# A change to a kernel

A Trainium2 kernel in Tile for eight cores. Each change is traced through the code before it is run; then its result is given, and at the end why.

## The inputs

From the reference program:

~~~python
kernel_name = 'mk_macaron_d1_jaxref_r8_c410d8'
~~~

The reference program's inputs, by name, type and shape, before any split over the cores:

~~~text
L0_attn_x: bfloat16 [4, 1024, 256]
L0_attn_Wr: bfloat16 [256, 256]
L0_attn_Wk: bfloat16 [256, 256]
L0_attn_Wv: bfloat16 [256, 256]
L0_attn_Wo: bfloat16 [256, 256]
L0_attn_decay: bfloat16 [256]
L0_attn_gn_weight: bfloat16 [256]
L0_attn_gn_bias: bfloat16 [256]
L0_ffn_router_w: bfloat16 [64, 256]
L0_ffn_gate_up_proj: bfloat16 [64, 128, 256]
L0_ffn_down_proj: bfloat16 [64, 256, 64]
L0_ffn_shared_gate_w: bfloat16 [64, 256]
L0_ffn_shared_up_w: bfloat16 [64, 256]
L0_ffn_shared_down_w: bfloat16 [256, 64]
L0_ffn_shared_expert_gate_w: bfloat16 [1, 256]
~~~

## The kernel

This version passes the check below. Lines that stand in the diff are not repeated here, as marked.

~~~python
# ... lines 1 to 28 stand in the diff
    x_in = ins["L0_attn_x"]
# ... lines 30 to 36 stand in the diff
        tc.sbuf_pool(name="work", bufs=1) as wk,
        tc.sbuf_pool(name="rot", bufs=3) as rot,
        tc.psum_pool(name="pgu", bufs=2) as pgu,
# ... lines 40 to 154 stand in the diff
                        hT[:, k, t * 128 : (t + 1) * 128],
                        rwT[:, k, :],
# ... lines 157 to 380 stand in the diff
~~~

## The check

Each version is built for the chip and then run in the instruction-level simulator with its race detector on. The run must end, and the outputs must be finite and agree with the reference within bounds. A version can fail by a data race, a semaphore race, a deadlock, NaN or inf, wrong values, a read of memory that it has not written, or a refusal by the build. The simulator fills memory that was never written with NaN and refuses most reads of bytes that still belong to an earlier tile. Tile gives a tile its slot at its first write; tiles of one tag take their slots in the order in which the code first writes them, while other ready work may be reordered; a deadlock over slots is found when the kernel is built.

## Change 1, to the kernel above

~~~diff
--- before.py
+++ after.py
@@ -1,28 +1,28 @@
-import math
 import numpy as np
 import concourse.bass as bass
 from concourse import mybir
 from concourse.masks import make_identity
 BF = mybir.dt.bfloat16
 F32 = mybir.dt.float32
-I32 = mybir.dt.int32
 ALU = mybir.AluOpType
 ACT = mybir.ActivationFunctionType
 AX = mybir.AxisListType
 GROUPS = [list(range(8))]
 NE = 64
-NPAIR = 32
+NP = 32
+NU = 17
+NT = 256
 def input_shard_spec():
-    return {"L0_attn_x": (("core_a", "core_b"), "hbm", None)}
+    return {"L0_attn_x": ("core_a", ("core_b", "hbm"), None)}
 def _core_table():
-    t = np.zeros((8, 128, 17), np.float32)
+    t = np.zeros((8, 128, 36), np.float32)
     for c in range(8):
-        half = c % 2
-        t[c, :, 0] = 512.0 * half
-        if half:
-            t[c, :, 1 + c - 1] = 1.0
-        t[c, :, 9 + (c // 2) * 2] = 1.0
-        t[c, :, 9 + (c // 2) * 2 + 1] = 1.0
+        g, q = c // 4, c % 4
+        t[c, :, q] = 1.0
+        for j in range(4):
+            if j < q:
+                t[c, :, 4 + 8 * (q - 1 - j) + 4 * g + j] = 1.0
+            t[c, :, 28 + 4 * g + j] = 1.0
     return t
 def kernel(tc, ins, outs):
     nc = tc.nc
@@ -30,7 +30,6 @@
     gu = ins["L0_ffn_gate_up_proj"]
     dn = ins["L0_ffn_down_proj"]
     out = outs[0]
-    pid = nc.sync.partition_id()
     table = nc.inline_tensor(_core_table(), name="core_table")
     with (
         tc.sbuf_pool(name="cst", bufs=1) as cst,
@@ -40,115 +39,79 @@
         tc.psum_pool(name="py", bufs=1) as py,
         tc.psum_pool(name="pm", bufs=2) as pm,
     ):
-        xb = wk.tile([128, 4, 256], BF, name="xb")
-        nc.sync.dma_start(out=xb[:], in_=x_in[0].rearrange("(t p) d -> p t d", p=128))
+        xb = [wk.tile([128, 2, 256], BF, name="xb%d" % s) for s in range(2)]
+        dnat = cst.tile([128, NP + 1, 256], BF, name="dnat")
+        wT = cst.tile([128, 2, NE * 128], BF, name="wT")
+        swT = cst.tile([128, 2, 2, 64], BF, name="swT")
+        swt = [cst.tile([128, 2, 64], BF, name="swt%d" % i) for i in range(2)]
+        rwt = cst.tile([128, 2, 64], BF, name="rwt")
         rwT = cst.tile([128, 2, 65], BF, name="rwT")
-        rwt = cst.tile([128, 2, 64], BF, name="rwt")
+        segw = cst.tile([128, 2], BF, name="segw")
+        gwb = cst.tile([128, 3, 2], BF, name="gwb")
+        ctab = cst.tile([128, 36], F32, name="ctab")
+        guv = gu[:, :, :].rearrange("e i h -> (e i) h")
+        def load_x(s):
+            nc.sync.dma_start(out=xb[s][:], in_=x_in[s].rearrange("(t p) d -> p t d", p=128))
+        def load_dn(c):
+            nc.sync.dma_start(
+                out=dnat[:, 4 * c : 4 * c + 4, :],
+                in_=dn[8 * c : 8 * c + 8, :, :].rearrange("(j e) (r q) i -> (e r) j (q i)", e=2, q=4),
+            )
+        def load_gu(c):
+            nc.sync.dma_start_transpose(out=wT[:, :, c * 512 : (c + 1) * 512], in_=guv[c * 512 : (c + 1) * 512, :])
+        load_x(0)
+        load_dn(0)
+        load_gu(0)
         nc.sync.dma_start_transpose(out=rwt[:], in_=ins["L0_ffn_router_w"][:, :])
-        segw = cst.tile([128, 2], BF, name="segw")
         nc.scalar.dma_start(
             out=segw[:], in_=ins["L0_ffn_shared_expert_gate_w"][0, :].rearrange("(k p) -> p k", p=128)
         )
-        gwb = cst.tile([128, 3, 2], BF, name="gwb")
-        for i, nm in enumerate(("L0_attn_gn_weight", "L0_attn_gn_bias", "L0_attn_decay")):
-            nc.scalar.dma_start(out=gwb[:, i, :], in_=ins[nm][:].rearrange("(k p) -> p k", p=128))
-        ctab = cst.tile([128, 17], F32, name="ctab")
-        nc.sync.dma_start(out=ctab[:], in_=table[bass.ds(pid, 1), :, :].rearrange("o p k -> (o p) k"))
-        dnat = cst.tile([128, NE, 128], BF, name="dnat")
-        sdnat = cst.tile([128, 128], BF, name="sdnat")
-        wT = cst.tile([128, 2, NE * 128], BF, name="wT")
-        swg = cst.tile([128, 2, 64], BF, name="swg")
-        swu = cst.tile([128, 2, 64], BF, name="swu")
-        guv = gu[:, :, :].rearrange("e i h -> (e i) h")
-        dnv = dn[:, :, :].rearrange("e (r q) i -> r e (q i)", q=2)
-        wav = {}
-        NCH = 16
-        for c in range(NCH):
-            n = NE * 128 // NCH
-            nc.sync.dma_start_transpose(out=wT[:, :, c * n : (c + 1) * n], in_=guv[c * n : (c + 1) * n, :])
-            ne = NE // NCH
-            nc.scalar.dma_start(out=dnat[:, c * ne : (c + 1) * ne, :], in_=dnv[:, c * ne : (c + 1) * ne, :])
-        nc.sync.dma_start_transpose(out=swg[:], in_=ins["L0_ffn_shared_gate_w"][:, :])
-        nc.sync.dma_start_transpose(out=swu[:], in_=ins["L0_ffn_shared_up_w"][:, :])
-        nc.scalar.dma_start(
-            out=sdnat[:], in_=ins["L0_ffn_shared_down_w"][:, :].rearrange("(r q) i -> r (q i)", q=2)
-        )
-        for nm in ("Wk", "Wv", "Wr", "Wo"):
-            wav[nm] = cst.tile([128, 2, 256], BF, name="a" + nm)
-            nc.sync.dma_start_transpose(out=wav[nm][:], in_=ins["L0_attn_" + nm][:, :])
+        load_gu(1)
+        load_dn(1)
+        load_gu(2)
+        load_gu(3)
         ident = cst.tile([128, 128], BF, name="ident")
         make_identity(nc, ident[:])
-        nc.vector.tensor_copy(rwT[:, :, 0:64], rwt[:])
-        nc.vector.tensor_copy(rwT[:, :, 64:65], segw[:].unsqueeze(2))
-        ones_bf = cst.tile([128, 128], BF, name="ones_bf")
-        nc.vector.memset(ones_bf[:], 1.0)
         mhalf = cst.tile([128, 4], F32, name="mhalf")
         nc.vector.memset(mhalf[:], -0.5)
-        onesN = cst.tile([128, 128], F32, name="onesN")
-        nc.vector.memset(onesN[:], 1.0 / (1024.0 * 256.0))
-        gwf = cst.tile([128, 3, 2], F32, name="gwf")
-        nc.vector.tensor_copy(gwf[:], gwb[:])
-        wdT = cst.tile([128, NPAIR, 256], BF, name="wdT")
-        sdT = cst.tile([64, 256], BF, name="sdT")
+        wdT = cst.tile([128, NP + 1, 256], BF, name="wdT")
         def down_T(j):
-            pt = pm.tile([128, 2, 128], BF, name="ptd", tag="m")
-            for q in range(2):
+            pt = pm.tile([128, 4, 64], F32, name="ptd", tag="m")
+            for q in range(4):
                 for e in range(2):
-                    nc.tensor.transpose(
-                        pt[e * 64 : (e + 1) * 64, q, :], dnat[:, 2 * j + e, q * 64 : (q + 1) * 64], ident[:]
+                    nc.tensor.matmul(
+                        pt[e * 64 : (e + 1) * 64, q, :],
+                        dnat[:, j, q * 64 : (q + 1) * 64],
+                        ident[:, e * 64 : (e + 1) * 64],
+                        start=True,
+                        stop=True,
                     )
-            nc.scalar.copy(wdT[:, j, :].rearrange("p (r q) -> p q r", q=2), pt[:])
-        def sdown_T():
-            pt = pm.tile([64, 2, 128], BF, name="pts", tag="m")
-            for q in range(2):
-                nc.tensor.transpose(pt[:, q, :], sdnat[:, q * 64 : (q + 1) * 64], ident[:])
-            nc.scalar.copy(sdT[:].rearrange("p (r q) -> p q r", q=2), pt[:])
-        dd = cst.tile([128, 2], F32, name="dd")
-        nc.scalar.activation(dd[:], gwf[:, 2, :], ACT.Tanh, scale=0.5)
-        nc.vector.tensor_scalar(dd[:], dd[:], 0.5, 0.5, ALU.mult, ALU.add)
-        nc.vector.tensor_scalar_max(dd[:], dd[:], 1e-7)
-        ld = cst.tile([128, 2], F32, name="ld")
-        nc.scalar.activation(ld[:], dd[:], ACT.Ln)
-        ti = cst.tile([128, 512], I32, name="ti")
-        nc.gpsimd.iota(ti[:], pattern=[[1, 512]], base=0, channel_multiplier=0)
-        tf = cst.tile([128, 512], F32, name="tf")
-        nc.gpsimd.tensor_copy(tf[:], ti[:])
-        cb = cst.tile([128, 2], F32, name="cb")
-        nc.vector.tensor_scalar(cb[:], ld[:], ctab[:, 0:1], math.log(1e10), ALU.mult, ALU.add)
-        ctb = cst.tile([128, 2, 512], BF, name="ctb")
-        pw = cst.tile([128, 2, 512], F32, name="pw")
-        for d in range(2):
-            nc.scalar.activation(pw[:, d, :], tf[:], ACT.Exp, scale=ld[:, d : d + 1], bias=cb[:, d : d + 1])
-            nc.vector.tensor_scalar_min(ctb[:, d, :], pw[:, d, :], 1.0)
-        for d in range(2):
-            nc.scalar.activation(pw[:, d, :], tf[:], ACT.Exp, scale=ld[:, d : d + 1], bias=ld[:, d : d + 1])
+            nc.scalar.copy(wdT[:, j, :].rearrange("p (r q) -> p q r", q=4), pt[:])
         def layernorm_T(src, tag):
-            st = wk.tile([128, 4, 6], F32, name="st" + tag)
-            mv = wk.tile([128, 4, 2], F32, name="mv" + tag)
-            rs = wk.tile([128, 4], F32, name="rs" + tag)
-            hb = wk.tile([128, 4, 256], BF, name="hb", tag="hb")
-            hT = wk.tile([128, 2, 512], BF, name="hT" + tag)
-            for t in range(4):
+            st = wk.tile([128, 2, 6], F32, name="st" + tag)
+            mv = wk.tile([128, 2, 2], F32, name="mv" + tag)
+            rs = wk.tile([128, 2], F32, name="rs" + tag)
+            hb = wk.tile([128, 2, 256], BF, name="hb" + tag)
+            hT = wk.tile([128, 2, NT], BF, name="hT" + tag)
+            for t in range(2):
                 nc.vector.bn_stats(st[:, t, :], src[:, t, :])
                 nc.vector.bn_aggr(mv[:, t, :], st[:, t, :])
             nc.vector.tensor_scalar_add(rs[:], mv[:, :, 1], 1e-5)
-            nc.gpsimd.tensor_tensor(rs[:], rs[:], mhalf[:], ALU.pow)
-            for t in range(4):
+            nc.gpsimd.tensor_tensor(rs[:], rs[:], mhalf[:, 0:2], ALU.pow)
+            pt = pm.tile([128, 2, NT], BF, name="ptl", tag="m")
+            for t in range(2):
                 nc.vector.tensor_scalar(
                     hb[:, t, :], src[:, t, :], mv[:, t, 0:1], rs[:, t : t + 1], ALU.subtract, ALU.mult
                 )
-            pt = pm.tile([128, 2, 512], BF, name="ptl", tag="m")
-            for t in range(4):
                 for k in range(2):
                     nc.tensor.transpose(
                         pt[:, k, t * 128 : (t + 1) * 128], hb[:, t, k * 128 : (k + 1) * 128], ident[:]
                     )
-            for k in range(2):
-                nc.scalar.copy(hT[:, k, :], pt[:, k, :])
+            nc.scalar.copy(hT[:], pt[:])
             return hT
-        def router(hT, tag):
-            lg = pm.tile([128, 4, 65], F32, name="lg", tag="m")
-            for t in range(4):
+        def router(hT, s, tag):
+            lg = pm.tile([128, 2, 65], F32, name="lg", tag="m")
+            for t in range(2):
                 for k in range(2):
                     nc.tensor.matmul(
                         lg[:, t, :],
@@ -157,224 +120,339 @@
                         start=(k == 0),
                         stop=(k == 1),
                     )
-            l = wk.tile([128, 4, 65], F32, name="l" + tag)
-            nc.vector.tensor_copy(l[:], lg[:])
-            m8 = wk.tile([128, 4, 8], F32, name="m8" + tag)
-            for t in range(4):
-                nc.vector.max(m8[:, t, :], l[:, t, 0:64])
-            e = wk.tile([128, 4, 64], F32, name="e" + tag)
-            nc.vector.tensor_tensor(e[:], l[:, :, 0:64], m8[:, :, 0:1].to_broadcast([128, 4, 64]), ALU.subtract)
-            nc.scalar.activation(e[:], e[:], ACT.Exp)
-            mk = wk.tile([128, 4, 64], F32, name="mk" + tag)
-            nc.vector.tensor_tensor(mk[:], l[:, :, 0:64], m8[:, :, 7:8].to_broadcast([128, 4, 64]), ALU.is_ge)
-            nc.vector.tensor_mul(mk[:], mk[:], e[:])
-            sm = wk.tile([128, 4], F32, name="sm" + tag)
-            nc.vector.tensor_reduce(sm[:], mk[:], AX.X, ALU.add)
-            nc.vector.tensor_scalar_mul(sm[:], sm[:], 2.0)
+            m8 = wk.tile([128, 2, 8], F32, name="m8" + tag)
+            nm = wk.tile([128, 2], F32, name="nm" + tag)
+            th = wk.tile([128, 2, 65], F32, name="th" + tag)
+            b = wk.tile([128, 2, 64], F32, name="b" + tag)
+            e = wk.tile([128, 2, 64], F32, name="e" + tag)
+            sm = wk.tile([128, 2], F32, name="sm" + tag)
+            cm = wk.tile([128, 2, 65], BF, name="cm" + tag)
+            for t in range(2):
+                nc.vector.max(m8[:, t, :], lg[:, t, 0:64])
+            nc.vector.tensor_scalar_mul(nm[:], m8[:, :, 0], -0.5)
+            for t in range(2):
+                nc.scalar.activation(th[:, t, 0:64], lg[:, t, 0:64], ACT.Tanh, scale=0.5, bias=nm[:, t : t + 1])
+            nc.scalar.activation(th[:, :, 64], lg[:, :, 64], ACT.Tanh, scale=0.5)
+            nc.vector.tensor_scalar(b[:], th[:, :, 0:64], -1.0, 1.0, ALU.mult, ALU.add)
+            nc.vector.reciprocal(b[:], b[:])
+            nc.vector.scalar_tensor_tensor(e[:], th[:, :, 0:64], 1.0, b[:], ALU.add, ALU.mult)
+            for t in range(2):
+                nc.vector.scalar_tensor_tensor(
+                    e[:, t, :],
+                    lg[:, t, 0:64],
+                    m8[:, t, 7:8],
+                    e[:, t, :],
+                    ALU.is_ge,
+                    ALU.mult,
+                    accum_out=sm[:, t : t + 1],
+                )
             nc.vector.reciprocal(sm[:], sm[:])
-            cm = wk.tile([128, 4, 65], BF, name="cm" + tag)
-            nc.vector.tensor_mul(cm[:, :, 0:64], mk[:], sm[:].unsqueeze(2).to_broadcast([128, 4, 64]))
-            th = wk.tile([128, 4], F32, name="th" + tag)
-            nc.scalar.activation(th[:], l[:, :, 64], ACT.Tanh, scale=0.5)
-            nc.vector.tensor_scalar(cm[:, :, 64], th[:], 0.25, 0.25, ALU.mult, ALU.add)
-            ct = pm.tile([65, 512], BF, name="ct", tag="m")
-            for t in range(4):
+            for t in range(2):
+                nc.vector.tensor_scalar(cm[:, t, 0:64], e[:, t, :], sm[:, t : t + 1], 0.5, ALU.mult, ALU.mult)
+            nc.vector.tensor_scalar(cm[:, :, 64], th[:, :, 64], 0.25, 0.25, ALU.mult, ALU.add)
+            ct = pm.tile([65, NT], BF, name="ct", tag="m")
+            for t in range(2):
                 nc.tensor.transpose(ct[:, t * 128 : (t + 1) * 128], cm[:, t, :], ident[:])
-            cT = wk.tile([65, 512], BF, name="cT" + tag)
+            cT = wk.tile([65, NT], BF, name="cT" + tag)
             nc.vector.tensor_copy(cT[:], ct[:])
-            dr = nc.dram_tensor("comb" + tag, [65, 512], BF)
+            dr = nc.dram_tensor("comb" + tag, [65, NT], BF)
             nc.sync.dma_start(out=dr[:, :], in_=cT[:])
-            wb = wk.tile([128, NPAIR + 1, 512], BF, name="wb", tag="wb")
+            wb = wk.tile([128, NP, NT], BF, name="wb%d" % s, tag="wb%d" % s)
+            wbs = wk.tile([128, 128], BF, name="wbs%d" % s, tag="wbs%d" % s)
             v = dr[0:64, :].rearrange("(j h) t -> h j t", h=2)
-            for c in range(4):
+            for c in range(2):
                 for h in range(2):
                     nc.sync.dma_start(
-                        out=wb[h * 64 : (h + 1) * 64, c * 8 : (c + 1) * 8, :],
-                        in_=v[h, c * 8 : (c + 1) * 8, :].unsqueeze(0).to_broadcast([64, 8, 512]),
+                        out=wb[h * 64 : (h + 1) * 64, c * 16 : (c + 1) * 16, :],
+                        in_=v[h, c * 16 : (c + 1) * 16, :].unsqueeze(0).to_broadcast([64, 16, NT]),
                     )
-            nc.sync.dma_start(out=wb[0:64, NPAIR, :], in_=dr[64:65, :].to_broadcast([64, 512]))
-            return wb
-        LAG = 4
-        def ffn(hT, wb, tag, prep):
-            yp = [py.tile([128, 2, 256], F32, name="yp%d" % i, tag="y%d" % i) for i in range(2)]
+            for h in range(2):
+                nc.sync.dma_start(
+                    out=wbs[h * 64 : (h + 1) * 64, :],
+                    in_=dr[64:65, h * 128 : (h + 1) * 128].to_broadcast([64, 128]),
+                )
+            return wb, wbs
+        def ffn(hT, wbt, s, lag, prep=None, pool_every=0):
+            wb, wbs = wbt
+            y = py.tile([128, 2, 256], F32, name="y%d" % s, tag="y%d" % s)
             hs = {}
-            def gate_up(j):
-                M = 128 if j < NPAIR else 64
-                g = pgu.tile([128, 512], F32, name="g", tag="g")
-                u = pgu.tile([128, 512], F32, name="u", tag="u")
-                for dst, off, sw in ((g, 0, swg), (u, 64, swu)):
-                    for k in range(2):
-                        if j < NPAIR:
-                            for e in range(2):
-                                c0 = (2 * j + e) * 128 + off
+            def up(i):
+                if i < NP // 2:
+                    g = pgu.tile([128, 2, NT], F32, name="g", tag="g")
+                    u = pgu.tile([128, 2, NT], F32, name="u", tag="u")
+                    for p in range(2):
+                        for dst, off in ((g, 0), (u, 64)):
+                            for k in range(2):
+                                for e in range(2):
+                                    c0 = (4 * i + 2 * p + e) * 128 + off
+                                    nc.tensor.matmul(
+                                        dst[e * 64 : (e + 1) * 64, p, :],
+                                        wT[:, k, c0 : c0 + 64],
+                                        hT[:, k, :],
+                                        start=(k == 0),
+                                        stop=(k == 1),
+                                    )
+                    w = wb[:, 2 * i : 2 * i + 2, :]
+                    shp = [128, 2, NT]
+                else:
+                    g = pgu.tile([128, 128], F32, name="gs", tag="g")
+                    u = pgu.tile([128, 128], F32, name="us", tag="u")
+                    for z, dst in enumerate((g, u)):
+                        for k in range(2):
+                            for h in range(2):
                                 nc.tensor.matmul(
-                                    dst[e * 64 : (e + 1) * 64, :],
-                                    wT[:, k, c0 : c0 + 64],
-                                    hT[:, k, :],
+                                    dst[h * 64 : (h + 1) * 64, :],
+                                    swt[z][:, k, :],
+                                    hT[:, k, h * 128 : (h + 1) * 128],
                                     start=(k == 0),
                                     stop=(k == 1),
                                 )
-                        else:
-                            nc.tensor.matmul(dst[0:64, :], sw[:, k, :], hT[:, k, :], start=(k == 0), stop=(k == 1))
-                s = rot.tile([128, 512], BF, name="s", tag="s")
-                nc.scalar.activation(s[0:M, :], g[0:M, :], ACT.Silu)
-                a = rot.tile([128, 512], BF, name="a", tag="a", bufs=LAG + 3)
-                nc.vector.tensor_mul(a[0:M, :], s[0:M, :], u[0:M, :])
-                hh = rot.tile([128, 512], BF, name="hh", tag="hh", bufs=LAG + 3)
-                nc.vector.tensor_mul(hh[0:M, :], a[0:M, :], wb[0:M, j, :])
-                hs[j] = hh
-            def down(j):
-                M = 128 if j < NPAIR else 64
-                rhs = wdT[:, j, :] if j < NPAIR else sdT[:]
-                hh = hs.pop(j)
-                for t in range(4):
-                    nc.tensor.matmul(
-                        yp[t // 2][:, t % 2, :],
-                        hh[0:M, t * 128 : (t + 1) * 128],
-                        rhs,
-                        start=(j == 0 and t % 2 == 0),
-                        stop=(j == NPAIR),
-                        skip_group_check=True,
-                    )
-            for j in range(NPAIR + 1 + LAG):
-                if j <= NPAIR:
-                    gate_up(j)
-                    if prep:
-                        if j < NPAIR:
-                            down_T(j)
-                        else:
-                            sdown_T()
-                if j >= LAG:
-                    down(j - LAG)
-            return yp
-        hT1 = layernorm_T(xb, "1")
-        wb1 = router(hT1, "1")
-        y1 = ffn(hT1, wb1, "1", True)
-        x2 = wk.tile([128, 4, 256], F32, name="x2")
-        for t in range(4):
-            nc.vector.tensor_add(x2[:, t, :], xb[:, t, :], y1[t // 2][:, t % 2, :])
-        hT2 = layernorm_T(x2, "2")
+                    w = wbs[:]
+                    shp = [128, 128]
+                sl = rot.tile(shp, BF, name="s", tag="s")
+                nc.scalar.activation(sl[:], g[:], ACT.Silu)
+                a = rot.tile(shp, BF, name="a", tag="a", bufs=14)
+                nc.vector.tensor_mul(a[:], sl[:], u[:])
+                eng = nc.gpsimd if pool_every and i % pool_every == pool_every - 1 else nc.vector
+                eng.tensor_mul(a[:], a[:], w)
+                hs[i] = a
+            def down(i):
+                a = hs.pop(i)
+                if i < NP // 2:
+                    for p in range(2):
+                        for t in range(2):
+                            nc.tensor.matmul(
+                                y[:, t, :],
+                                a[:, p, t * 128 : (t + 1) * 128],
+                                wdT[:, 2 * i + p, :],
+                                start=(i == 0 and p == 0 and t == 0),
+                                stop=False,
+                                skip_group_check=True,
+                            )
+                else:
+                    for t in range(2):
+                        nc.tensor.matmul(
+                            y[:, t, :],
+                            a[t * 64 : (t + 1) * 64, :],
+                            wdT[t * 64 : (t + 1) * 64, NP, :],
+                            start=False,
+                            stop=True,
+                            skip_group_check=True,
+                        )
+            for i in range(NU + lag):
+                if prep is not None:
+                    prep(i)
+                if i < NU:
+                    up(i)
+                if i >= lag:
+                    down(i - lag)
+            return y
+        hT1A = layernorm_T(xb[0], "1A")
+        nc.gpsimd.tensor_copy(rwT[:, :, 0:64], rwt[:])
+        nc.gpsimd.tensor_copy(rwT[:, :, 64:65], segw[:].unsqueeze(2))
+        wb1A = router(hT1A, 0, "1A")
+        wav = {}
+        for c in range(1, 8):
+            if c > 1:
+                load_dn(c)
+            if 2 * c + 1 > 3:
+                load_gu(2 * c)
+                load_gu(2 * c + 1)
+            if c == 2:
+                load_x(1)
+        nc.sync.dma_start_transpose(out=swt[0][:], in_=ins["L0_ffn_shared_gate_w"][:, :])
+        nc.sync.dma_start_transpose(out=swt[1][:], in_=ins["L0_ffn_shared_up_w"][:, :])
+        for h in range(2):
+            nc.sync.dma_start(
+                out=dnat[h * 64 : (h + 1) * 64, NP, :],
+                in_=ins["L0_ffn_shared_down_w"][:, :].rearrange("(r q) i -> r (q i)", q=4),
+            )
+        for nm in ("Wk", "Wv", "Wr", "Wo"):
+            wav[nm] = cst.tile([128, 2, 256], BF, name="a" + nm)
+            nc.sync.dma_start_transpose(out=wav[nm][:], in_=ins["L0_attn_" + nm][:, :])
+        for i, nm in enumerate(("L0_attn_gn_weight", "L0_attn_gn_bias", "L0_attn_decay")):
+            nc.sync.dma_start(out=gwb[:, i, :], in_=ins[nm][:].rearrange("(k p) -> p k", p=128))
+        pid = nc.gpsimd.partition_id()
+        nc.gpsimd.dma_start(out=ctab[:], in_=table[bass.ds(pid, 1), :, :].rearrange("o p k -> (o p) k"))
+        def prep(i):
+            for j in (2 * i, 2 * i + 1):
+                if j <= NP:
+                    down_T(j)
+        y1A = ffn(hT1A, wb1A, 0, 9, prep=prep)
+        ones_bf = cst.tile([128, 128], BF, name="ones_bf")
+        nc.gpsimd.memset(ones_bf[:], 1.0)
+        onesN = cst.tile([128, 128], F32, name="onesN")
+        nc.gpsimd.memset(onesN[:], 1.0 / (1024.0 * 256.0))
+        zer = cst.tile([128, NT], F32, name="zer")
+        nc.gpsimd.memset(zer[:], 0.0)
+        gwf = cst.tile([128, 3, 2], F32, name="gwf")
+        nc.vector.tensor_copy(gwf[:], gwb[:])
+        dd = cst.tile([128, 2], F32, name="dd")
+        nc.scalar.activation(dd[:], gwf[:, 2, :], ACT.Tanh, scale=0.5)
+        nc.vector.tensor_scalar(dd[:], dd[:], 0.5, 0.5, ALU.mult, ALU.add)
+        nc.vector.tensor_scalar_max(dd[:], dd[:], 1e-7)
+        pw = cst.tile([128, 2, NT], F32, name="pw")
+        ctb = cst.tile([128, 2, NT], F32, name="ctb")
+        P = cst.tile([128, 2, 4], F32, name="P")
+        cf = cst.tile([128, 2, 8], F32, name="cf")
+        pt_ = cst.tile([128, 2, 8], F32, name="pt_")
+        F = cst.tile([128, 2], F32, name="F")
+        for d in range(2):
+            nc.vector.tensor_tensor_scan(
+                pw[:, d, :], dd[:, d : d + 1].to_broadcast([128, NT]), zer[:], 1.0, ALU.mult, ALU.add
+            )
+        nc.gpsimd.memset(P[:], 1.0)
+        nc.gpsimd.tensor_copy(P[:, :, 1], pw[:, :, NT - 1])
+        for i in (2, 3):
+            nc.gpsimd.tensor_mul(P[:, :, i], P[:, :, i - 1], P[:, :, 1])
+        nc.gpsimd.tensor_mul(pt_[:, :, 0:4], P[:], ctab[:, 0:4].unsqueeze(1).to_broadcast([128, 2, 4]))
+        nc.vector.tensor_reduce(F[:], pt_[:, :, 0:4], AX.X, ALU.add)
+        nc.vector.tensor_scalar_mul(F[:], F[:], 1e10)
+        for d in range(2):
+            nc.gpsimd.tensor_scalar_mul(cf[:, d, :], ctab[:, 4:12], P[:, d, 0:1])
+            for i in (1, 2):
+                nc.gpsimd.tensor_scalar_mul(pt_[:, d, :], ctab[:, 4 + 8 * i : 12 + 8 * i], P[:, d, i : i + 1])
+                nc.gpsimd.tensor_add(cf[:, d, :], cf[:, d, :], pt_[:, d, :])
+        for d in range(2):
+            nc.vector.tensor_scalar(ctb[:, d, 0:1], F[:, d : d + 1], 1.0, None, ALU.min)
+            nc.vector.tensor_scalar(
+                ctb[:, d, 1:NT], pw[:, d, 0 : NT - 1], F[:, d : d + 1], 1.0, ALU.mult, ALU.min
+            )
         WoTg = cst.tile([128, 2, 256], BF, name="WoTg")
-        for k in range(2):
-            nc.vector.tensor_scalar_mul(WoTg[:, k, :], wav["Wo"][:, k, :], gwf[:, 0, k : k + 1])
         gbb = cst.tile([128, 2, 128], BF, name="gbb")
         for k in range(2):
-            nc.vector.tensor_scalar_mul(gbb[:, k, :], ones_bf[:], gwf[:, 1, k : k + 1])
+            nc.gpsimd.tensor_scalar_mul(WoTg[:, k, :], wav["Wo"][:, k, :], gwf[:, 0, k : k + 1])
+            nc.gpsimd.tensor_scalar_mul(gbb[:, k, :], ones_bf[:], gwf[:, 1, k : k + 1])
         cp = pm.tile([128, 2, 256], F32, name="cp", tag="m")
         for k in range(2):
             nc.tensor.matmul(cp[:, 0, :], ones_bf[:], WoTg[:, k, :], start=(k == 0), stop=(k == 1))
         for k in range(2):
             nc.tensor.matmul(cp[:, 1, :], gbb[:, k, :], wav["Wo"][:, k, :], start=(k == 0), stop=(k == 1))
-        gwW = cst.tile([128, 256], F32, name="gwW")
-        gbW = cst.tile([128, 256], F32, name="gbW")
-        nc.vector.tensor_copy(gwW[:], cp[:, 0, :])
-        nc.vector.tensor_copy(gbW[:], cp[:, 1, :])
-        for t in range(4):
-            nc.gpsimd.tensor_add(x2[:, t, :], x2[:, t, :], gbW[:])
-        S = wk.tile([128, 2, 512], F32, name="S")
-        th = wk.tile([128, 2, 512], F32, name="thr")
-        ob = wk.tile([128, 2, 512], BF, name="ob")
-        carry = wk.tile([128, 2], F32, name="carry")
-        carr_all = wk.tile([128, 8, 2], F32, name="carr_all")
-        for d in range(2):
-            kp = pgu.tile([128, 512], F32, name="kp", tag="g")
-            vp = pgu.tile([128, 512], F32, name="vp", tag="u")
-            for nm, dst in (("Wk", kp), ("Wv", vp)):
+        gwgb = cst.tile([128, 2, 256], F32, name="gwgb")
+        nc.scalar.copy(gwgb[:], cp[:])
+        gwW = gwgb[:, 0, :]
+        gbW = gwgb[:, 1, :]
+        hT1B = layernorm_T(xb[1], "1B")
+        wb1B = router(hT1B, 1, "1B")
+        def attention(y, s):
+            tg = "AB"[s]
+            x2 = wk.tile([128, 2, 256], F32, name="x2" + tg)
+            for t in range(2):
+                nc.vector.tensor_add(x2[:, t, :], xb[s][:, t, :], y[:, t, :])
+            hT = layernorm_T(x2, "2" + tg)
+            pj = {}
+            kc = wk.tile([128, 2, NT], F32, name="kc" + tg)
+            S = wk.tile([128, 2, NT], F32, name="S" + tg)
+            th = wk.tile([128, 2, NT], F32, name="thr" + tg)
+            ob = wk.tile([128, 2, NT], BF, name="ob" + tg)
+            carry = wk.tile([128, 2], F32, name="carry" + tg)
+            carr_all = wk.tile([128, 8, 2], F32, name="carr_all" + tg)
+            for nm in ("Wk", "Wv", "Wr"):
+                pj[nm] = pm.tile([128, 2, NT], F32, name="p" + nm, tag="m")
+                for d in range(2):
+                    for k in range(2):
+                        nc.tensor.matmul(
+                            pj[nm][:, d, :],
+                            wav[nm][:, k, d * 128 : (d + 1) * 128],
+                            hT[:, k, :],
+                            start=(k == 0),
+                            stop=(k == 1),
+                        )
+                if nm == "Wk":
+                    nc.vector.tensor_mul(kc[:], ctb[:], pj[nm][:])
+                elif nm == "Wv":
+                    nc.vector.tensor_mul(kc[:], kc[:], pj[nm][:])
+                else:
+                    nc.scalar.activation(th[:], pj[nm][:], ACT.Tanh, scale=0.5)
+            for d in range(2):
+                nc.vector.tensor_tensor_scan(
+                    S[:, d, :], dd[:, d : d + 1].to_broadcast([128, NT]), kc[:, d, :], 0.0, ALU.mult, ALU.add
+                )
+            nc.vector.tensor_copy(carry[:], S[:, :, NT - 1])
+            with tc.collective(replica_groups=GROUPS, shared_outs=[carr_all[:]], sems=1) as cc:
+                inc = cc.remote_dma_broadcast_einops(
+                    carr_all[:], carry[:], remote_sem=cc.sems[0], repeat="R p f -> S p R f"
+                )
+                cc.wait_inc(cc.sems[0], inc, acquire=[carr_all[:]])
+            for t in range(2):
+                nc.gpsimd.tensor_add(x2[:, t, :], x2[:, t, :], gbW)
+            cin = wk.tile([128, 2], F32, name="cin" + tg)
+            ctmp = wk.tile([128, 2, 8], F32, name="ctmp" + tg)
+            nc.vector.tensor_mul(ctmp[:], carr_all[:].rearrange("p r f -> p f r"), cf[:])
+            nc.vector.tensor_reduce(cin[:], ctmp[:], AX.X, ALU.add)
+            st2 = wk.tile([128, 2], F32, name="st2" + tg)
+            sq = wk.tile([128, 2, NT], BF, name="sq" + tg)
+            for d in range(2):
+                nc.vector.scalar_tensor_tensor(
+                    S[:, d, :], pw[:, d, :], cin[:, d : d + 1], S[:, d, :], ALU.mult, ALU.add
+                )
+            nc.vector.scalar_tensor_tensor(
+                ob[:], th[:], 1.0, S[:], ALU.add, ALU.mult, accum_out=st2[:, 0:1]
+            )
+            nc.scalar.activation(sq[:], ob[:], ACT.Square, accum_out=st2[:, 1:2])
+            st_all = wk.tile([128, 8, 2], F32, name="st_all" + tg)
+            with tc.collective(replica_groups=GROUPS, shared_outs=[st_all[:]], sems=1) as cc:
+                inc = cc.remote_dma_broadcast_einops(
+                    st_all[:], st2[:], remote_sem=cc.sems[0], repeat="R p f -> S p R f"
+                )
+                cc.wait_inc(cc.sems[0], inc, acquire=[st_all[:]])
+            Y = py.tile([128, 2, 256], F32, name="Y" + tg, tag="y%d" % s)
+            for t in range(2):
                 for k in range(2):
                     nc.tensor.matmul(
-                        dst[:], wav[nm][:, k, d * 128 : (d + 1) * 128], hT2[:, k, :], start=(k == 0), stop=(k == 1)
+                        Y[:, t, :],
+                        ob[:, k, t * 128 : (t + 1) * 128],
+                        WoTg[:, k, :],
+                        start=(k == 0 and t == 0),
+                        stop=(k == 1),
+                        skip_group_check=True,
                     )
-            ks = rot.tile([128, 512], F32, name="ks", tag="ks", bufs=2)
-            nc.scalar.copy(ks[:], kp[:])
-            kc = rot.tile([128, 512], F32, name="kc", tag="kc", bufs=2)
-            nc.gpsimd.tensor_mul(kc[:], ks[:], ctb[:, d, :])
-            kv = rot.tile([128, 512], F32, name="kv", tag="kv", bufs=2)
-            nc.vector.tensor_mul(kv[:], kc[:], vp[:])
-            nc.vector.tensor_tensor_scan(
-                S[:, d, :], dd[:, d : d + 1].to_broadcast([128, 512]), kv[:], 0.0, ALU.mult, ALU.add
-            )
-            nc.vector.tensor_copy(carry[:, d : d + 1], S[:, d, 511:512])
-        with tc.collective(replica_groups=GROUPS, shared_outs=[carr_all[:]], sems=1) as cc:
-            inc = cc.remote_dma_broadcast_einops(
-                carr_all[:], carry[:], remote_sem=cc.sems[0], repeat="R p f -> S p R f"
-            )
-            cc.wait_inc(cc.sems[0], inc, acquire=[carr_all[:]])
-        for d in range(2):
-            rp = pgu.tile([128, 512], F32, name="rp", tag="g")
-            for k in range(2):
-                nc.tensor.matmul(
-                    rp[:], wav["Wr"][:, k, d * 128 : (d + 1) * 128], hT2[:, k, :], start=(k == 0), stop=(k == 1)
-                )
-            nc.scalar.activation(th[:, d, :], rp[:], ACT.Tanh, scale=0.5)
-        cin = wk.tile([128, 2], F32, name="cin")
-        ctmp = wk.tile([128, 2, 8], F32, name="ctmp")
-        nc.vector.tensor_mul(
-            ctmp[:], carr_all[:].rearrange("p r f -> p f r"), ctab[:, 1:9].unsqueeze(1).to_broadcast([128, 2, 8])
-        )
-        nc.vector.tensor_reduce(cin[:], ctmp[:], AX.X, ALU.add)
-        st8 = wk.tile([128, 4], F32, name="st8")
-        sq = wk.tile([128, 512], BF, name="sq")
-        for d in range(2):
-            nc.vector.scalar_tensor_tensor(S[:, d, :], pw[:, d, :], cin[:, d : d + 1], S[:, d, :], ALU.mult, ALU.add)
-            nc.vector.scalar_tensor_tensor(
-                ob[:, d, :], th[:, d, :], 1.0, S[:, d, :], ALU.add, ALU.mult, accum_out=st8[:, d : d + 1]
-            )
-            nc.scalar.activation(sq[:], ob[:, d, :], ACT.Square, accum_out=st8[:, 2 + d : 3 + d])
-        st2 = wk.tile([128, 2], F32, name="st2")
-        nc.vector.tensor_reduce(st2[:], st8[:].rearrange("p (s d) -> p s d", d=2), AX.X, ALU.add)
-        st_all = wk.tile([128, 8, 2], F32, name="st_all")
-        with tc.collective(replica_groups=GROUPS, shared_outs=[st_all[:]], sems=1) as cc:
-            inc = cc.remote_dma_broadcast_einops(
-                st_all[:], st2[:], remote_sem=cc.sems[0], repeat="R p f -> S p R f"
-            )
-            cc.wait_inc(cc.sems[0], inc, acquire=[st_all[:]])
-        Y = [py.tile([128, 2, 256], F32, name="Y%d" % i, tag="y%d" % i) for i in range(2)]
-        for t in range(4):
-            for k in range(2):
-                nc.tensor.matmul(
-                    Y[t // 2][:, t % 2, :],
-                    ob[:, k, t * 128 : (t + 1) * 128],
-                    WoTg[:, k, :],
-                    start=(k == 0 and t % 2 == 0),
-                    stop=(k == 1),
-                    skip_group_check=True,
-                )
-        stm = wk.tile([128, 2, 8], F32, name="stm")
-        nc.vector.tensor_mul(
-            stm[:], st_all[:].rearrange("p r f -> p f r"), ctab[:, 9:17].unsqueeze(1).to_broadcast([128, 2, 8])
-        )
-        str_ = wk.tile([128, 2], F32, name="str_")
-        nc.vector.tensor_reduce(str_[:], stm[:], AX.X, ALU.add)
-        mp = pm.tile([128, 2], F32, name="mp", tag="m")
-        nc.tensor.matmul(mp[:], onesN[:], str_[:], start=True, stop=True)
-        ms = wk.tile([128, 2], F32, name="ms")
-        nc.vector.tensor_copy(ms[:], mp[:])
-        nv = wk.tile([128, 4], F32, name="nv")
-        nc.vector.tensor_mul(nv[:, 0:1], ms[:, 0:1], ms[:, 0:1])
-        nc.vector.tensor_sub(nv[:, 0:1], ms[:, 1:2], nv[:, 0:1])
-        nc.vector.tensor_scalar(nv[:, 0:1], nv[:, 0:1], 0.25, 1e-5, ALU.mult, ALU.add)
-        nc.gpsimd.tensor_tensor(nv[:, 1:2], nv[:, 0:1], mhalf[:, 0:1], ALU.pow)
-        nc.vector.tensor_scalar_mul(nv[:, 1:2], nv[:, 1:2], 0.5)
-        nc.vector.tensor_scalar(nv[:, 2:3], ms[:, 0:1], nv[:, 1:2], -1.0, ALU.mult, ALU.mult)
-        x3 = wk.tile([128, 4, 256], F32, name="x3")
-        for t in range(4):
-            nc.vector.scalar_tensor_tensor(x2[:, t, :], gwW[:], nv[:, 2:3], x2[:, t, :], ALU.mult, ALU.add)
-            nc.vector.scalar_tensor_tensor(
-                x3[:, t, :], Y[t // 2][:, t % 2, :], nv[:, 1:2], x2[:, t, :], ALU.mult, ALU.add
-            )
-        hT3 = layernorm_T(x3, "3")
-        wb3 = router(hT3, "3")
-        y3 = ffn(hT3, wb3, "3", False)
-        fo = wk.tile([128, 1024], BF, name="fo")
-        for t in range(4):
-            nc.vector.tensor_add(fo[:, t * 256 : (t + 1) * 256], x3[:, t, :], y3[t // 2][:, t % 2, :])
-        fall = wk.tile([128, 8, 1024], BF, name="fall")
-        with tc.collective(replica_groups=GROUPS, shared_outs=[fall[:]], sems=1) as cc:
-            inc = cc.remote_dma_broadcast_einops(
-                fall[:], fo[:], remote_sem=cc.sems[0], repeat="R p f -> S p R f"
-            )
-            cc.wait_inc(cc.sems[0], inc, acquire=[fall[:]])
-        ov = out[:, :, :].rearrange("b (h t p) d -> p (b h) t d", h=2, p=128)
-        for r in range(8):
-            eng = nc.sync if r % 2 else nc.scalar
-            eng.dma_start(out=ov[:, r], in_=fall[:, r, :].rearrange("p (t d) -> p t d", d=256))
+            stm = wk.tile([128, 2, 8], F32, name="stm" + tg)
+            nc.vector.tensor_mul(
+                stm[:],
+                st_all[:].rearrange("p r f -> p f r"),
+                ctab[:, 28:36].unsqueeze(1).to_broadcast([128, 2, 8]),
+            )
+            sr = wk.tile([128, 2], F32, name="sr" + tg)
+            nc.vector.tensor_reduce(sr[:], stm[:], AX.X, ALU.add)
+            mp = pm.tile([128, 2], F32, name="mp", tag="m")
+            nc.tensor.matmul(mp[:], onesN[:], sr[:], start=True, stop=True)
+            ms = wk.tile([128, 2], F32, name="ms" + tg)
+            nc.vector.tensor_copy(ms[:], mp[:])
+            nv = wk.tile([128, 4], F32, name="nv" + tg)
+            nc.vector.scalar_tensor_tensor(nv[:, 0:1], ms[:, 0:1], ms[:, 0:1], ms[:, 1:2], ALU.mult, ALU.subtract)
+            nc.vector.tensor_scalar(nv[:, 0:1], nv[:, 0:1], -0.25, 1e-5, ALU.mult, ALU.add)
+            nc.gpsimd.tensor_tensor(nv[:, 1:2], nv[:, 0:1], mhalf[:, 0:1], ALU.pow)
+            nc.vector.tensor_scalar_mul(nv[:, 1:2], nv[:, 1:2], 0.5)
+            nc.vector.tensor_scalar(nv[:, 2:3], ms[:, 0:1], nv[:, 1:2], -1.0, ALU.mult, ALU.mult)
+            x3 = wk.tile([128, 2, 256], F32, name="x3" + tg)
+            for t in range(2):
+                nc.vector.scalar_tensor_tensor(x2[:, t, :], gwW, nv[:, 2:3], x2[:, t, :], ALU.mult, ALU.add)
+                nc.vector.scalar_tensor_tensor(
+                    x3[:, t, :], Y[:, t, :], nv[:, 1:2], x2[:, t, :], ALU.mult, ALU.add
+                )
+            hT3 = layernorm_T(x3, "3" + tg)
+            wb3 = router(hT3, s, "3" + tg)
+            return x3, hT3, wb3
+        def emit(x3, y, s):
+            fo = wk.tile([128, 2, 256], BF, name="fo%d" % s)
+            fall = wk.tile([128, 8, 512], BF, name="fall%d" % s)
+            for t in range(2):
+                nc.vector.tensor_add(fo[:, t, :], x3[:, t, :], y[:, t, :])
+            with tc.collective(replica_groups=GROUPS, shared_outs=[fall[:]], sems=1) as cc:
+                inc = cc.remote_dma_broadcast_einops(
+                    fall[:], fo[:].rearrange("p t d -> p (t d)"), remote_sem=cc.sems[0], repeat="R p f -> S p R f"
+                )
+                cc.wait_inc(cc.sems[0], inc, acquire=[fall[:]])
+            for g in range(2):
+                nc.sync.dma_start(
+                    out=out[2 * g + s, :, :].rearrange("(q t p) d -> p (q t) d", t=2, p=128),
+                    in_=fall[:, 4 * g : 4 * g + 4, :].rearrange("p q (t d) -> p (q t) d", t=2),
+                )
+        x3A, hT3A, wb3A = attention(y1A, 0)
+        y1B = ffn(hT1B, wb1B, 1, 4, pool_every=2)
+        x3B, hT3B, wb3B = attention(y1B, 1)
+        y3A = ffn(hT3A, wb3A, 0, 4, pool_every=2)
+        emit(x3A, y3A, 0)
+        y3B = ffn(hT3B, wb3B, 1, 4, pool_every=2)
+        emit(x3B, y3B, 1)
~~~

### Trace

1. The diff, in order.
 - Header: `NPAIR` becomes `NP=32`, with `NU=17` and `NT=256` added. The shard spec splits dim 0 by core_a and dim 1 by core_b and hbm. The table grows from 17 to 36 columns.
 - Loads: `xb` becomes two tiles, `dnat` is [128,33,256], and `swT`, `swt`, `load_x`, `load_dn` and `load_gu` are new.
 - `down_T`: matmuls against identity slices into an F32 tile of tag m.
 - `layernorm_T` and `router`: two token tiles, with exp replaced by tanh.
 - `ffn`: pairs two expert pairs per unit, with a token-split shared unit; tags g, u, s, a, y0, y1.
 - Decay constants: built by a scan and powers.
 - `attention` and `emit`: run once per stream s, with three collectives per stream instead of three in all.

2. Do the shard and the table agree? The old code loaded one sequence half of 512 rows per core, with half = c%2. Now each core has `x_in[s]` for s=0,1 with 256 rows, g=c//4, q=c%4. Output row `2*g+s`, tokens `(q t p)` with t=2, p=128 gives 4*2*128=1024. Source rank 4g+q is `fall[:, 4*g:4*g+4]`. Core 5 (g=1, q=1) lands at sequences 2 and 3, tokens 256..511. Both cover four sequences of 1024, consistent with the replaced split.

3. Down weights. In `"(j e) (r q) i -> (e r) j (q i)"`, the r stride is 4*64=256 over 64 values, spanning 16384, which is the e stride, so (e r) is a single dim. `dnat[e*64+r, j, q*64+i]` holds dn[2j+e][4r+q][i]. The matmul has K=128, M=64, N=64, and `ident[:, e*64:(e+1)*64]` selects rows e*64+r, so `pt[e*64+i, q, r]` is right and the copy `"p (r q) -> p q r"` puts it at 4r+q. All eight matmuls are single-shot with `start=True`; clearing written bits does not clear data. The tile is 4*64*4=1024 bytes, one bank. For j=32, the two trips of the loop over h fill both halves before use.

4. Coverage of loads. `load_dn`: 0, 1, then 2..7, giving j 0..31. `load_gu`: 0..3, then c=2 gives 4,5, through c=7 giving 14,15; 16*512=8192 columns. `load_x(1)` is at c=2, before `layernorm_T(xb[1], "1B")`. `swt`, `gwb`, `wav` and `ctab` are traced before their readers. `swT` has neither write nor read, so it feeds no unwritten bytes to anything.

5. Router. With x=(l-max)/2, (1+tanh x)/(1-tanh x)=exp(l-max). `nm` is -0.5*max and scale is 0.5. Since x≤0, `b` is between 1 and 2, so no division by zero. The fused mask has `lg` from PSUM and `e` from SBUF, hence one PSUM tensor input. `sm` gets the sum through `accum_out`; 0.5/sm equals the old 1/(2*sum). `th[:, :, 64]` is written before its read. Cancellation near tanh=-1 costs about 1e-7 absolute, harmless beside a maximum of 1. It closes.

6. Unit `up`. At i=0, experts are 0..3; at i=8, c0 begins at 32*128; at i=15, experts are 60..63. `g` is 2*256*4=2048 bytes, exactly one bank. For each p the order is k=0 (e=0,1), then k=1 (e=0,1). Does p=1's `start` harm p=0? By then p=0 is complete. The halves e occupy different quadrants. `wb[:, 2*i:2*i+2, :]` matches j=2i+p. At i=16, half h holds tokens h*128 on, and `wbs` is loaded the same way. The multiply on GpSimd touches only `a` and `w`, both SBUF.

7. Unit `down`. Only i=0, p=0, t=0 has `start`; t=1 finds cleared bits and overwrites, and all later ones add. This is the one-start idiom for a shared bank that the Trainium skill's PSUM page permits for disjoint columns. At i=16, t=0 uses operand partitions 0..63 and t=1 uses 64..127, both writing bank y. Is that a bank conflict? The PSUM page warns that matmuls of different row tiles into one bank and quadrant may collide, and queue order does not separate them. On silicon this is a real exposure, and nothing printed puts a wait between the two. The columns differ (`y[:, 0, :]` and `y[:, 1, :]`), so there is no byte overlap for a detector that goes by bytes; whether the simulator models concurrent row tiles is not shown. This stays an open risk of kind B.

8. Slots. In the first `ffn`, lag 9 means at most 10 live `a` tiles against 14. `prep` reaches j=32 at i=16, before `down(16)` at trip 25, while `down(0)` at trip 9 uses j=0,1 made at trip 0. PSUM: g and u with two buffers make 4 banks, y0 and y1 make 2, m makes 2; total 8. Tag y0 goes y1A, YA, y3A, and each is read into x2 or x3 before the next first write needs the slot. Tag m in attention: Wk, Wv, Wr need at most two at once, since Wk is consumed by `kc` independently of Wr. `wb0` is rewritten by router 3A after ffn 1A finishes, without waiting on anything later. No slot cycle appears.

9. Space, bytes per partition. Constants: dnat 16896, wT 32768, wdT 16896, wav 4096, pw and ctb 4096, gwgb 2048, zer and WoTg 2048, the rest about 3.9 K; about 82.7 K. Work: xb, wb and wbs 35328; six layernorms at 2176; four routers at 2496; two attentions at 12704; emit 18432; sum 102208. rot: 3*1024+14*1024=17408. The total is about 202.4 thousand against about 212,800. It fits, with about 10 thousand left.

10. Decay. The scan from 1.0 with zero addend gives pw[t]=d^(t+1). `P` is [1, D, D², D³] with D=d^256. F=1e10*D^q, and ctb[t]=min(F*d^t,1), matching the old 1e10 factor and clamp. Underflow gives zero where the true value is negligible; no NaN results. `zer` is set before the scan.

11. Carries. Power m=q-1-j stands in columns 4+8m+4g+j. For core 7 (q=3): rank 4 gets D², rank 5 gets D, rank 6 gets 1. `cf` sums the column blocks 4:12, 12:20 and 20:28 with P0, P1 and P2. The weighted carry sum is the incoming state, and pw*cin adds its decay. Each `carr_all` and `st_all` has its own name per stream and its own `wait_inc` with `acquire`, so no read precedes arrival.

12. Norm. `st2` sums both d over [2,256]; columns 28+4g..+3 pick the four cores of the sequence; onesN divides by 1024*256. `nv` holds mean²-E[x²], times -0.25 plus 1e-5, the old quantity with signs exchanged. `gbW` is added to x2 after layernorm 2 has read x2. `gwW` and `Y` are used as before. `cp` and `pj` each finish one column group before starting the next in their bank.

13. Weighing. Layout, arithmetic, slots and space close. The riskiest new access is the pair of 64-row matmuls in the last `down`, closed in bytes by the disjoint columns `y[:, t, :]` but not in bank timing. It is only a possible fault, and depends on unseen modelling. The forecast is a pass, with B the main alternative.

Verdict before the run: it passes the check (chance of passing: 73 in 100).

### Result

The version failed with a data race.

~~~text
concourse.bass_interp.WorkerRaceCondition: Worker process crashed during simulation: 1 (exit code 1), 2 (exit code 1), 3 (exit code 1), 4 (exit code 1), 5 (exit code 1), 6 (exit code 1), 7 (exit code 1), 8 (exit code 1)
Worker 1 raised bass_rust.PsumBankConflict: PSUM bank conflict (core 0): PE WRITE(y0_240) and the earlier PE WRITE(y0_240) both use PSUM bank 4, partitions 0-31, and nothing orders them: the earlier instruction is PE instruction #1206 and engine PE is only synchronized with PE instructions through #1132. PSUM collision: two Tensor Engine matmuls from different row tiles (stationary operands at SBUF partitions 0 and 64, tiling mode 64x128) write the same PSUM bank quadrant (partitions 0-127 and 0-127) without ordering. The PE array runs different row tiles of one tiling mode concurrently; on tr [cut]
Prior Instruction I-1018 :  PE Matmult out=[dt.float32@y0_240_set:[[512, 128], [1, 256]]] in=[dt.bfloat16@wdT_140_set+8192:[[8448, 64], [1, 256]], dt.bfloat16@a_979_set:[[128, 64], [1, 128]]] start_tensor_calc=False stop_tensor_calc=True tile_size=(64, 128) tile_position=(0, 0) ldweights=False  layer=timed_kernel
Current Instruction I-1019 :  PE Matmult out=[dt.float32@y0_240_set+256:[[512, 128], [1, 256]]] in=[dt.bfloat16@wdT_140_set+548864:[[8448, 64], [1, 256]], dt.bfloat16@a_979_set+8192:[[128, 64], [1, 128]]] start_tensor_calc=False stop_tensor_calc=True tile_size=(64, 128) tile_position=(64, 0) ldweights=False  update:S[PE_88]+=38 layer=timed_kernel
Prior Instruction Traceback:
File "kernel.py", line 281, in kernel
y1A = ffn(hT1A, wb1A, 0, 9, prep=prep)
File "kernel.py", line 248, in ffn
down(i - lag)
File "kernel.py", line 234, in down
nc.tensor.matmul(
~~~

## Trying a fix

Step 7 found this: the last `down` of `y1A` issues matmuls I-1018 and I-1019 at tile positions (0, 0) and (64, 0), both into bank 4 through `y0_240`, unordered. A repair must use one row tile; zero-padded 128-row weights do so and keep the token split.

~~~diff
--- before.py
+++ after.py
@@ -75,5 +75,7 @@
         mhalf = cst.tile([128, 4], F32, name="mhalf")
         nc.vector.memset(mhalf[:], -0.5)
-        wdT = cst.tile([128, NP + 1, 256], BF, name="wdT")
+        wdT = cst.tile([128, NP, 256], BF, name="wdT")
+        wds = cst.tile([128, 2, 256], BF, name="wds")
+        nc.vector.memset(wds[:], 0.0)
         def down_T(j):
             pt = pm.tile([128, 4, 64], F32, name="ptd", tag="m")
@@ -87,5 +89,12 @@
                         stop=True,
                     )
-            nc.scalar.copy(wdT[:, j, :].rearrange("p (r q) -> p q r", q=4), pt[:])
+            if j < NP:
+                nc.scalar.copy(wdT[:, j, :].rearrange("p (r q) -> p q r", q=4), pt[:])
+            else:
+                for e in range(2):
+                    nc.scalar.copy(
+                        wds[e * 64 : (e + 1) * 64, e, :].rearrange("p (r q) -> p q r", q=4),
+                        pt[e * 64 : (e + 1) * 64, :, :],
+                    )
         def layernorm_T(src, tag):
             st = wk.tile([128, 2, 6], F32, name="st" + tag)
@@ -234,6 +243,6 @@
                         nc.tensor.matmul(
                             y[:, t, :],
-                            a[t * 64 : (t + 1) * 64, :],
-                            wdT[t * 64 : (t + 1) * 64, NP, :],
+                            a[:],
+                            wds[:, t, :],
                             start=False,
                             stop=True,
~~~

Both shared matmuls now read partitions 0 to 127, so no two row tiles meet in a bank. Each `wds[:, t, :]` holds the weights in half t and zeros elsewhere, so finite rows of the other token half add nothing. `wds` costs 1024 bytes and the smaller `wdT` gives back 512, well within the space left. The main risk is a later fault in the attention or collectives that this stop hid. Chance of passing: 77 in 100.

The patched version passed the check.

The check passed, so the reported conflict is gone and no later fault showed; the patched version was not run on a chip. The patch cures the fault and keeps the token-split shared unit. It gives up the 64-row contractions: half of each 128-row product is now zeros. "A repair must use one row tile" is too strong: separate banks, or a wait between the two matmuls, would also do. All four `ffn` calls share the mended lines.

## Why change 1 failed

The deciding rule stands in the message and on the Trainium skill's PSUM page: different row tiles of one tiling mode may not write one bank and quadrant at the same time, and software must order them. Before the change, the shared unit's operands both started at partition 0, so it had one row tile.

A chip is exposed to the same fault: the page measured two row tiles in one bank and quadrant, with error 1004 at four or more fp32 columns per matmul; here there are 256.

The trace in hindsight. Step 7 had the two matmuls, the shared bank and the page's warning, then leaned on "there is no byte overlap for a detector that goes by bytes". The columns are indeed disjoint, but nothing shown said that the detector goes by bytes, and the message goes by bank and quadrant. The PSUM page says to guard by bank and quadrant, not by address. Step 13 gave the disjoint columns weight again and was wrong to call the pair only a possible fault, though step 7 had found no wait between the two.

The kernel before the change showed the contrast: `hh[0:M, ...]` with M=64 against `sdT[:]`, with no second 64-row tile.

Step 9's count of space holds: with every tile padded to 32 bytes, a recount gives 202080 bytes per partition, close to its 202.4 thousand and within about 212,800. The patched version adds a net 512 bytes.

To carry over. Where matmuls contract over only part of the 128 partitions, check whether two that use different row tiles write one PSUM bank and quadrant with no wait between them; disjoint columns do not separate row tiles.
